# A change to a kernel

A Trainium2 kernel in Tile for eight cores. Each change is traced through the code before it is run; then its result is given, and at the end why.

## The reference

~~~python
import numpy as np
import jax
import jax.numpy as jnp
def _softmax(x, axis=-1):
    return jax.nn.softmax(x, axis=axis)
def _gelu(x):
    return jax.nn.gelu(x, approximate=True)
def _silu(x):
    return jax.nn.silu(x)
def _sigmoid(x):
    return jax.nn.sigmoid(x)
def _layernorm(x, axis=-1, eps=1e-05):
    m = jnp.mean(x, axis=axis, keepdims=True)
    v = jnp.var(x, axis=axis, keepdims=True)
    return (x - m) / jnp.sqrt(v + eps)
def _scatter_add(tgt, idx, src, axis=0):
    return tgt.at[idx].add(src)
def _segment_sum(src, seg, n):
    return jax.ops.segment_sum(src, seg, n)
kernel_name = 'mk_seq_postln_d1_jaxref_r4_0ffbc5'
def setup_float32(seed: int=0):
    np.random.seed(seed)
    _w = jnp.asarray
    def _L0_attn_setup():
        import math
        import jax, jax.numpy as jnp
        import numpy as np
        NUM_HEAD = 16
        EMB = 512
        HEAD_DIM = EMB // NUM_HEAD
        B, T = (2, 512)
        def get_slopes(n):
            start = 2 ** (-2 ** (-(math.log2(n) - 3)))
            return np.array([start * start ** i for i in range(n)], dtype=np.float32)
        key = jax.random.key(0)
        ks = jax.random.split(key, 5)
        x = jax.random.normal(ks[0], (B, T, EMB), jnp.float32)
        def w(k, scale=0.02):
            return jax.random.normal(k, (EMB, EMB), jnp.float32) * scale
        return {'x': x, 'Wq': w(ks[1]), 'bq': jnp.zeros((EMB,), jnp.float32), 'Wk': w(ks[2]), 'bk': jnp.zeros((EMB,), jnp.float32), 'Wv': w(ks[3]), 'bv': jnp.zeros((EMB,), jnp.float32), 'Wo': w(ks[4], scale=0.02 / math.sqrt(24)), 'bo': jnp.zeros((EMB,), jnp.float32)}
    _L0_attn_in = _L0_attn_setup()
    def _L0_ffn_setup():
        import jax, jax.numpy as jnp
        import numpy as np
        D_MODEL = 512
        D_FF = 2048
        N_EXPERTS = 4
        B, S = (2, 512)
        key = jax.random.key(0)
        ks = jax.random.split(key, 6)
        scale = 0.02
        return {'hidden_states': jax.random.normal(ks[0], (B, S, D_MODEL), dtype=jnp.float32), 'Wr': jax.random.normal(ks[1], (D_MODEL, N_EXPERTS), dtype=jnp.float32) * scale, 'br': jnp.zeros((N_EXPERTS,), dtype=jnp.float32), 'Wg': jax.random.normal(ks[2], (N_EXPERTS, D_MODEL, D_FF), dtype=jnp.float32) * scale, 'Wu': jax.random.normal(ks[3], (N_EXPERTS, D_MODEL, D_FF), dtype=jnp.float32) * scale, 'Wd': jax.random.normal(ks[4], (N_EXPERTS, D_FF, D_MODEL), dtype=jnp.float32) * scale}
    _L0_ffn_in = _L0_ffn_setup()
    _d = {'L0_attn_x': _L0_attn_in['x'], 'L0_attn_Wq': _L0_attn_in['Wq'], 'L0_attn_bq': _L0_attn_in['bq'], 'L0_attn_Wk': _L0_attn_in['Wk'], 'L0_attn_bk': _L0_attn_in['bk'], 'L0_attn_Wv': _L0_attn_in['Wv'], 'L0_attn_bv': _L0_attn_in['bv'], 'L0_attn_Wo': _L0_attn_in['Wo'], 'L0_attn_bo': _L0_attn_in['bo'], 'L0_ffn_Wr': _L0_ffn_in['Wr'], 'L0_ffn_br': _L0_ffn_in['br'], 'L0_ffn_Wg': _L0_ffn_in['Wg'], 'L0_ffn_Wu': _L0_ffn_in['Wu'], 'L0_ffn_Wd': _L0_ffn_in['Wd']}
    _x0 = _d['L0_attn_x']
    _d['L0_attn_x'] = jax.random.normal(jax.random.fold_in(jax.random.key(0), 1), (4, 512, 512), dtype=_x0.dtype)
    del _x0
    return _d
def reference_float32(L0_attn_x, L0_attn_Wq, L0_attn_bq, L0_attn_Wk, L0_attn_bk, L0_attn_Wv, L0_attn_bv, L0_attn_Wo, L0_attn_bo, L0_ffn_Wr, L0_ffn_br, L0_ffn_Wg, L0_ffn_Wu, L0_ffn_Wd):
    def _L0_attn_ref(x, Wq, bq, Wk, bk, Wv, bv, Wo, bo):
        import math
        import jax, jax.numpy as jnp
        import numpy as np
        NUM_HEAD = 16
        EMB = 512
        HEAD_DIM = EMB // NUM_HEAD
        B, T = (2, 512)
        def get_slopes(n):
            start = 2 ** (-2 ** (-(math.log2(n) - 3)))
            return np.array([start * start ** i for i in range(n)], dtype=np.float32)
        Bx, Tx, C = x.shape
        slopes = jnp.asarray(get_slopes(NUM_HEAD))
        def split_heads(y):
            return y.reshape(Bx, Tx, NUM_HEAD, HEAD_DIM).transpose(0, 2, 1, 3)
        q = split_heads(x @ Wq + bq)
        k = split_heads(x @ Wk + bk)
        v = split_heads(x @ Wv + bv)
        attn = jnp.einsum('bhqd,bhkd->bhqk', q, k) / jnp.sqrt(jnp.float32(HEAD_DIM))
        alibi = -slopes[:, None, None] * (Tx - 1 - jnp.arange(Tx, dtype=jnp.float32))[None, None, :]
        attn = attn + alibi
        causal = jnp.tril(jnp.ones((Tx, Tx), dtype=bool))[None, None]
        attn = jnp.where(causal, attn, jnp.finfo(jnp.float32).min)
        p = jax.nn.softmax(attn, axis=-1)
        out = jnp.einsum('bhqk,bhkd->bhqd', p, v).transpose(0, 2, 1, 3).reshape(Bx, Tx, C)
        return out @ Wo + bo
    def _L0_ffn_ref(hidden_states, Wr, br, Wg, Wu, Wd):
        import jax, jax.numpy as jnp
        import numpy as np
        D_MODEL = 512
        D_FF = 2048
        N_EXPERTS = 4
        B, S = (2, 512)
        b, s, d = hidden_states.shape
        x = hidden_states.reshape(-1, d)
        logits = x @ Wr + br
        probs = jax.nn.softmax(logits, axis=-1)
        top_w, top_idx = jax.lax.top_k(probs, 1)
        g = jnp.einsum('td,edf->tef', x, Wg)
        u = jnp.einsum('td,edf->tef', x, Wu)
        h = jax.nn.silu(g) * u
        y = jnp.einsum('tef,efd->ted', h, Wd)
        sel = jnp.take_along_axis(y, top_idx[:, :, None], axis=1)[:, 0]
        out = sel * top_w
        return out.reshape(b, s, d)
    x = L0_attn_x
    x = _layernorm(x + _L0_attn_ref(x, L0_attn_Wq, L0_attn_bq, L0_attn_Wk, L0_attn_bk, L0_attn_Wv, L0_attn_bv, L0_attn_Wo, L0_attn_bo), axis=-1)
    x = _layernorm(x + _L0_ffn_ref(x, L0_ffn_Wr, L0_ffn_br, L0_ffn_Wg, L0_ffn_Wu, L0_ffn_Wd), axis=-1)
    return x
_drawn_inputs = setup_float32
def setup_float32(seed=0):
    import zlib
    import numpy as np
    out = dict(_drawn_inputs(seed))
    spreads = {'L0_attn_bq': (0.0, 0.8),
     'L0_attn_bk': (0.0, 0.8),
     'L0_attn_bv': (0.0, 0.8),
     'L0_attn_bo': (0.0, 0.1),
     'L0_ffn_br': (0.0, 0.394)}
    factors = {'L0_attn_Wq': 8.0, 'L0_attn_Wk': 8.0, 'L0_attn_Wv': 4.601, 'L0_attn_Wo': 3.733}
    for name, (base, spread) in spreads.items():
        noise = np.random.default_rng([zlib.crc32(name.encode()), seed]).standard_normal(out[name].shape)
        drawn = base * np.exp(spread * noise) if base else spread * noise
        out[name] = jnp.asarray(drawn.astype(out[name].dtype))
    for name, factor in factors.items():
        out[name] = (out[name] * factor).astype(out[name].dtype)
    return out
def setup_inputs():
    return {k: jnp.asarray(v).astype(jnp.bfloat16) for k, v in setup_float32(0).items()}
def reference(**inputs):
    out = reference_float32(**{k: v.astype(jnp.float32) for k, v in inputs.items()})
    return jax.tree.map(lambda v: v.astype(jnp.bfloat16), out)
~~~

## The kernel

This version passes the check below.

~~~python
import math
import numpy as np
import ml_dtypes
import concourse.bass as bass
from concourse import mybir
from concourse.libnrt import (
    PhysicalAddress,
    get_dma_mask_from_physical,
    logical_to_physical_core_id,
)
from concourse.kernels.custom_comms.operand import DstId, remote_transfer
BF = mybir.dt.bfloat16
F32 = mybir.dt.float32
I32 = mybir.dt.int32
I16 = mybir.dt.int16
ALU = mybir.AluOpType
ACTF = mybir.ActivationFunctionType
AX = mybir.AxisListType
NEG = -1e30
FILL = (0, 0, 0, 0)
SLOPES = np.array([2.0 ** (-0.5 * (h + 1)) for h in range(16)], dtype=np.float32)
def input_shard_spec():
    return {
        "L0_attn_x": (("core_a", "core_b"), None, None),
        "L0_ffn_Wg": (None, None, "hbm"),
        "L0_ffn_Wu": (None, None, "hbm"),
        "L0_ffn_Wd": (None, "hbm", None),
    }
def _tile_of(c, t):
    return c if t == 0 else 3 - c
def _consts():
    base = np.zeros((2, 128, 768), np.float32)
    kaug = np.zeros((2, 128, 512), np.float32)
    p = np.arange(128)
    cm = np.zeros((2, 128, 256), np.float32)
    for c in range(2):
        order = [c, 1 - c, 3 - c, 2 + c]
        kpos = np.concatenate([t * 128 + p for t in order])
        for t, off, nk in ((0, 0, 256), (1, 256, 512)):
            q = _tile_of(c, t) * 128 + p
            k = kpos[:nk] if t == 0 else kpos.reshape(4, 128)[[0, 2, 1, 3]].reshape(-1)
            base[c, :, off : off + nk] = np.where(
                k[None, :] <= q[:, None], (k[None, :] - 256).astype(np.float32), NEG
            )
        ma = np.zeros(512)
        mb = np.zeros(512)
        if c == 0:
            ma[128:256] = NEG
        else:
            mb[384:512] = NEG
        for j in range(4):
            for r, v in enumerate((kpos - 256.0, np.ones(512), ma, mb)):
                kaug[c, 32 * j + r] = v
    tri = (p[:, None] < p[None, :]).astype(np.float32)
    e0 = np.zeros((128, 128))
    e0[0] = 1.0
    e01 = np.zeros((128, 128))
    e01[0:2] = 1.0
    offr = np.zeros((128, 8))
    offr[0] = np.tile([0.0, -512.0, 512.0, -1024.0], 2)
    offr[1] = np.tile([0.0, 1.0, 0.0, 1.0], 2)
    cst = np.concatenate([tri, np.ones((128, 128)), NEG * (p[:, None] > p[None, :]), e0, e01, offr], axis=1)
    fc = np.zeros((128, 64), np.float32)
    fc[:, 0:8] = np.tile([4.0, 3.0, 2.0, 1.0], 2)
    fc[:, 16:24] = np.tile([1.0, -1.0, 1.0, -1.0], 2)
    fc[:, 48] = -0.5
    for g in range(4):
        fc[:, 49 + g] = 1.0 / (math.sqrt(32.0) * SLOPES[4 * g + p // 32])
    fc[:, 24:32] = 128.0 * np.arange(8)[None, :] + p[:, None]
    iota = np.tile(np.arange(1024, dtype=np.int16)[None, :], (128, 1))
    b = ml_dtypes.bfloat16
    return base.astype(b), kaug.astype(b), cst.astype(b), fc, iota
def _phys(arm, r):
    return logical_to_physical_core_id(arm.logical - arm.logical % 8 + r, arm.node_id_4, trn_type="TRN2")
def _send(tcc, arm, jobs):
    transfers = []
    for r, mask, sem, src, dst in jobs:
        ph = _phys(arm, r)
        pa = PhysicalAddress.from_phys(ph)
        m = get_dma_mask_from_physical(arm.pa.phys, ph) & mask
        transfers.append(
            remote_transfer(
                dst_ids=[DstId(rid=pa.rid, pnc=pa.pnc)],
                dma_engine_mask=m,
                remote_sem=sem.sem,
                src=src,
                dst=dst,
            )
        )
    tcc.remote_dma_fused(transfers)
def kernel(tc, ins, outs):
    nc = tc.nc
    out = outs[0]
    x = ins["L0_attn_x"]
    Pool = mybir.EngineType.Pool
    ALL8 = [list(range(8))]
    d = {k.replace("L0_attn_", "").replace("L0_ffn_", ""): v for k, v in ins.items()}
    base_np, kaug_np, cst_np, fc_np, iota_np = _consts()
    base_d = nc.inline_tensor(base_np, name="c_base")
    kaug_d = nc.inline_tensor(kaug_np, name="c_kaug")
    ident_d = nc.inline_tensor(np.eye(128).astype(ml_dtypes.bfloat16), name="c_ident")
    cst_d = nc.inline_tensor(cst_np, name="c_cst")
    fc_d = nc.inline_tensor(fc_np, name="c_fc")
    iota_d = nc.inline_tensor(iota_np, name="c_iota")
    with tc.sbuf_pool(name="sb", bufs=1) as sb, tc.sbuf_pool(name="wk", bufs=2) as wk, tc.psum_pool(
        name="ps", bufs=1
    ) as ps, tc.manual_schedule(engines={mybir.EngineType.PE, mybir.EngineType.Activation, mybir.EngineType.DVE, mybir.EngineType.SP}):
        def S(shape, dt, name, tag=None):
            return sb.tile(shape, dt, name=name, tag=tag or name)
        rings = {}
        for tag, n in (("s", 2), ("t", 4), ("o", 2)):
            rings[tag] = [ps.tile([128, 512], F32, name=f"bank_{tag}{i}", tag=f"bank_{tag}{i}") for i in range(n)]
        def P(tag, dt=F32):
            bank = rings[tag].pop(0)
            rings[tag].append(bank)
            return bank if dt == F32 else bank[:].bitcast(BF)
        zt = S([128, 512], BF, "zt")
        nc.vector.memset(zt[:], 0.0)
        brow = S([128, 1032], BF, "brow")
        nc.vector.memset(brow[:], 0.0)
        def warm(n):
            for _ in range(n):
                bank = P("t")
                nc.tensor.matmul(bank[:], lhsT=zt[:, 0:128], rhs=zt[:], start=True, stop=True)
        for bank in rings["s"] + rings["o"] + rings["t"]:
            nc.tensor.matmul(bank[:], lhsT=zt[:, 0:128], rhs=zt[:], start=True, stop=True)
        ident_t = S([128, 128], BF, "ident")
        nc.scalar.dma_start(out=ident_t[:], in_=ident_d[:, :])
        ident = ident_t[:]
        wkk = S([128, 4, 512], BF, "wkk")
        nc.scalar.dma_start(out=wkk[:], in_=d["Wk"].rearrange("(k p) n -> p k n", p=128))
        wr = S([128, 4, 4], BF, "wr")
        pid_sp = nc.sync.partition_id()
        c = pid_sp % 2
        first_sp = pid_sp == 0
        xs = S([128, 2, 512], BF, "xs")
        for i, tl in enumerate((c, 3 - c)):
            nc.sync.dma_start(out=xs[:, i, :], in_=x[0, bass.ds(tl * 128, 128), :])
        bqk = S([128, 2, 4], BF, "bqk")
        nc.sync.dma_start(out=bqk[:, 1, :], in_=d["bk"].rearrange("(g p) -> p g", p=128))
        nc.sync.dma_start(out=bqk[:, 0, :], in_=d["bq"].rearrange("(g p) -> p g", p=128))
        fcs = S([128, 64], F32, "fcs")
        nc.scalar.dma_start(out=fcs[:], in_=fc_d[:, :])
        wq = S([128, 4, 512], BF, "wq")
        nc.sync.dma_start(out=wq[:], in_=d["Wq"].rearrange("(k p) n -> p k n", p=128))
        base = S([128, 768], BF, "base")
        nc.sync.dma_start(out=base[:], in_=base_d[bass.ds(c, 1), :, :].rearrange("o p n -> (o p) n"))
        wv = S([128, 4, 512], BF, "wv")
        nc.sync.dma_start(out=wv[:], in_=d["Wv"].rearrange("(k p) n -> p k n", p=128))
        cst = S([128, 648], BF, "cst")
        nc.sync.dma_start(out=cst[:], in_=cst_d[:, :])
        nc.gpsimd.dma_start(out=brow[0:1, 0:512], in_=d["bv"].rearrange("(o n) -> o n", o=1))
        qaugt = S([128, 4, 2, 128], BF, "qaugt")
        qaugm = [qaugt[:, g] for g in range(4)]
        kaug = S([128, 512], BF, "kaug")
        nc.sync.dma_start(out=kaug[:], in_=kaug_d[bass.ds(c, 1), :, :].rearrange("o p n -> (o p) n"))
        nc.gpsimd.dma_start(out=brow[0:1, 512:1024], in_=d["bo"].rearrange("(o n) -> o n", o=1))
        for i in range(2):
            nc.gpsimd.dma_start(
                out=brow[0:1, 1024 + 4 * i : 1028 + 4 * i], in_=d["br"].rearrange("(o n) -> o n", o=1)
            )
        nc.sync.dma_start(out=wr[:], in_=d["Wr"].rearrange("(k p) n -> p k n", p=128))
        KO = S([128, 4, 256], BF, "KO")
        KP = S([128, 4, 256], BF, "KP")
        XO = S([128, 2, 512], BF, "XO")
        gate = S([1, 64], BF, "gate")
        wo = S([128, 4, 512], BF, "wo")
        iota = S([128, 1024], I16, "iota")
        wg, wu, wd = [], [], []
        for e in range(4):
            wgu = S([128, 2, 4, 1024], BF, f"wgu{e}")
            wg.append(wgu[:, 0])
            wu.append(wgu[:, 1])
            wd.append(S([128, 8, 512], BF, f"wd{e}"))
        def load_gu(r, hf):
            for e in (2 * r, 2 * r + 1):
                for w, src in ((wg[e], d["Wg"]), (wu[e], d["Wu"])):
                    nc.sync.dma_start(
                        out=w[:, :, 512 * hf : 512 * hf + 512],
                        in_=src[e, :, 512 * hf : 512 * hf + 512].rearrange("(k p) n -> p k n", p=128),
                    )
        def load_d(r):
            for e in (2 * r, 2 * r + 1):
                nc.sync.dma_start(out=wd[e][:], in_=d["Wd"][e].rearrange("(f p) n -> p f n", p=128))
        def load_first():
            nc.sync.dma_start(out=gate[0:1, 0:32], in_=VP[0:1, 0, 0, 0:32])
            nc.sync.dma_start(out=wo[:], in_=d["Wo"].rearrange("(k p) n -> p k n", p=128))
            nc.sync.dma_start(out=iota[:], in_=iota_d[:, :])
            load_gu(0, 0)
            load_gu(1, 0)
            load_gu(0, 1)
        def load_second():
            nc.sync.dma_start(out=gate[0:1, 32:64], in_=XO[0:1, 0, 0:32])
            load_gu(1, 1)
            load_d(0)
            load_d(1)
        tri = cst[:, 0:128]
        ones = cst[:, 128:256]
        msk = cst[:, 256:384]
        e0 = cst[:, 384:512]
        e01 = cst[:, 512:640]
        offr = cst[:, 640:648]
        QTz = [S([128, 4, 256], BF, f"QTz{g}") for g in range(4)]
        for g in range(4):
            nc.vector.memset(QTz[g][:].rearrange("p j n -> p (j n)"), 0.0)
        nc.vector.memset(qaugt[:].rearrange("p g t n -> p (g t n)"), 0.0)
        nc.vector.memset(qaugt[:].rearrange("p g t (j n) -> p (g t j) n", n=32)[:, :, 0:1], 1.0)
        for t in range(2):
            nc.vector.memset(
                qaugt[:, :, t, :].rearrange("p g (j n) -> p g j n", n=32)[:, :, :, 2 + t : 3 + t], 1.0
            )
        bf32 = S([128, 2, 4], F32, "bf32")
        nc.vector.tensor_copy(out=bf32[:, 1, :], in_=bqk[:, 1, :])
        nc.vector.tensor_tensor(out=bf32[:, 0, :], in0=bqk[:, 0, :], in1=fcs[:, 49:53], op=ALU.mult)
        VO = S([128, 2, 16, 33], BF, "VO")
        VP = S([128, 2, 16, 33], BF, "VP")
        nc.vector.memset(VO[:, :, :, 32:33], 1.0)
        xT = S([128, 4, 256], BF, "xT")
        for half in range(2):
            pt = P("o", BF)
            for q in range(4):
                k, i = 2 * half + q // 2, q % 2
                nc.tensor.transpose(pt[:, 128 * q : 128 * q + 128], xs[:, i, 128 * k : 128 * k + 128], ident)
            dst = xT[:, 2 * half : 2 * half + 2, :].rearrange("p k n -> p (k n)")
            if half == 0:
                nc.scalar.copy(out=dst, in_=pt[:, 0:512])
            else:
                nc.vector.tensor_copy(out=dst, in_=pt[:, 0:512])
        QT = [S([128, 256], BF, f"QT{g}") for g in range(4)]
        def kblk(g, sl):
            return (KP if sl % 2 else KO)[:, g, 128 * (sl // 2) : 128 * (sl // 2) + 128]
        def vblk(sl, h):
            return (VP if sl % 2 else VO)[:, sl // 2, h, :]
        def kproj(g):
            pk = P("t")
            for k in range(4):
                nc.tensor.matmul(
                    pk[:, 0:256], lhsT=wkk[:, k, 128 * g : 128 * g + 128], rhs=xT[:, k, :], start=k == 0, stop=k == 3
                )
            if g % 2 == 0:
                nc.scalar.activation(
                    out=KO[:, g, :], in_=pk[:, 0:256], func=ACTF.Identity, bias=bf32[:, 1, g : g + 1], scale=1.0
                )
            else:
                nc.vector.tensor_scalar(
                    out=KO[:, g, :], in0=pk[:, 0:256], scalar1=bf32[:, 1, g : g + 1], scalar2=None, op0=ALU.add
                )
        def qproj(g):
            pq = P("t")
            for k in range(4):
                nc.tensor.matmul(
                    pq[:, 0:256], lhsT=wq[:, k, 128 * g : 128 * g + 128], rhs=xT[:, k, :], start=k == 0, stop=k == 3
                )
            qb = bf32[:, 0, g : g + 1]
            qs = fcs[:, 49 + g : 50 + g]
            if g == 0:
                nc.vector.tensor_scalar(
                    out=QT[g][:], in0=pq[:, 0:256], scalar1=qs, scalar2=qb, op0=ALU.mult, op1=ALU.add
                )
                for j in range(4):
                    r = slice(32 * j, 32 * j + 32)
                    if j < 2:
                        nc.scalar.activation(
                            out=QTz[g][r, j, :], in_=pq[r, 0:256], func=ACTF.Identity, bias=bf32[r, 0, g : g + 1],
                            scale=fcs[r, 49 + g : 50 + g],
                        )
                    else:
                        nc.vector.tensor_copy(out=QTz[g][r, j, :], in_=QT[g][r, :])
            else:
                nc.scalar.activation(out=QT[g][:], in_=pq[:, 0:256], func=ACTF.Identity, bias=qb, scale=qs)
                for j in range(4):
                    r = slice(32 * j, 32 * j + 32)
                    nc.gpsimd.tensor_copy(out=QTz[g][r, j, :], in_=QT[g][r, :])
        def vproj(i):
            pv = P("t")
            for k in range(4):
                nc.tensor.matmul(
                    pv[:], lhsT=xT[:, k, 128 * i : 128 * i + 128], rhs=wv[:, k, :], start=k == 0, stop=False
                )
            nc.tensor.matmul(pv[:], lhsT=e0, rhs=brow[:, 0:512], start=False, stop=True)
            nc.scalar.copy(out=VO[:, i, :, 0:32], in_=pv[:].rearrange("p (h e) -> p h e", e=32))
        def smax(g, j, t):
            n, o = ((256, 0), (512, 256))[t]
            r = slice(32 * j, 32 * j + 32)
            pa = P("s")
            q = slice(128 * t, 128 * t + 128)
            m = n // 2
            lh = QTz[g][:, j, q]
            if FILL[g] and t == 0:
                nc.tensor.matmul(
                    pa[:, 0 : FILL[g]], lhsT=zt[:, 0:128], rhs=zt[:, 0 : FILL[g]], start=True, stop=True
                )
            for n2, kk in enumerate((KO, KP)):
                rh = kk[:, g, 0:m]
                nc.tensor.matmul(pa[:, m * n2 : m * n2 + m], lhsT=lh, rhs=rh, start=n2 == 0, stop=n2 == 1)
            junk = wk.tile([128, 512], BF, name="junk", tag="junk", bufs=4)
            nc.vector.tensor_tensor_reduce(
                out=junk[:, 0:n], in0=pa[:, 0:n], in1=base[:, o : o + n], scale=-1.0,
                scalar=3e38, op0=ALU.add, op1=ALU.min, accum_out=qaugm[g][:, t, 32 * j + 1 : 32 * j + 2],
            )
        qa = [None] * 4
        def augT(g):
            pt = P("o", BF)
            for t in range(2):
                nc.tensor.transpose(pt[:, 128 * t : 128 * t + 128], qaugm[g][:, t, :], ident)
            qa[g] = S([128, 256], BF, f"qa{g}")
            if g == 3:
                nc.vector.tensor_copy(out=qa[g][:], in_=pt[:, 0:256])
            else:
                nc.scalar.copy(out=qa[g][:], in_=pt[:, 0:256])
        EX = {}
        def expo(g, u):
            banks = [P("t") for _ in range(4)]
            for b2 in range(2):
                bl = 2 * u + b2
                kb = slice(128 * bl, 128 * bl + 128)
                w = 256 if u == 0 else 128
                qs = slice(256 - w, 256)
                for src, lh in ((QT[g], kblk(g, bl)), (qa[g], kaug[:, kb])):
                    for j in range(4):
                        r = slice(32 * j, 32 * j + 32)
                        nc.tensor.matmul(
                            banks[j][:, w * b2 : w * b2 + w], lhsT=lh[r], rhs=src[r, qs],
                            start=(b2 == 0 and src is QT[g]), stop=False,
                        )
            for j in range(4):
                nc.tensor.matmul(banks[j][:, 0:128], lhsT=ident, rhs=msk, start=False, stop=True)
            for j in range(4):
                n = 512 if u == 0 else 256
                e = wk.tile([128, n], BF, name=f"e{u}", tag=f"e{u}", bufs=8)
                nc.scalar.activation(out=e[:], in_=banks[j][:, 0:n], func=ACTF.Exp, scale=float(SLOPES[4 * g + j]))
                EX[g, u, j] = e
        OT = S([128, 4, 2, 128], BF, "OT")
        ON = {}
        def pv(g, ts=(0, 1)):
            po = P("o")
            pov = po[:, 0:264].rearrange("p (t j e) -> p t j e", t=2, e=33)
            for j in range(4):
                h = 4 * g + j
                e0, e1 = EX[g, 0, j], EX[g, 1, j]
                parts = (
                    ((e0[:, 0:128], 0), (e0[:, 256:384], 1)),
                    ((e0[:, 128:256], 0), (e0[:, 384:512], 1), (e1[:, 0:128], 2), (e1[:, 128:256], 3)),
                )
                for t in ts:
                    for n, (lh, bl) in enumerate(parts[t]):
                        nc.tensor.matmul(
                            pov[:, t, j, :], lhsT=lh, rhs=vblk(bl, h), start=n == 0, stop=n == len(parts[t]) - 1
                        )
            w = slice(ts[0], ts[-1] + 1)
            n = len(ts)
            rec = wk.tile([128, 2, 4, 1], F32, name="rec", tag="rec")
            nc.vector.reciprocal(out=rec[:, w], in_=pov[:, w, :, 32:33])
            on = wk.tile([128, 2, 4, 32], BF, name="on", tag="on")
            nc.vector.tensor_tensor(
                out=on[:, w], in0=pov[:, w, :, 0:32], in1=rec[:, w].to_broadcast([128, n, 4, 32]), op=ALU.mult
            )
            ON[g] = on
        def pvB(g, ts=(0, 1)):
            on = ON[g]
            pt = P("o", BF)
            for t in ts:
                nc.tensor.transpose(
                    pt[:, 128 * t : 128 * t + 128], on[:, t].rearrange("p j e -> p (j e)"), ident
                )
            a, b = 128 * ts[0], 128 * ts[-1] + 128
            dst = OT[:, g].rearrange("p t n -> p (t n)")[:, a:b]
            if g < 2:
                nc.scalar.copy(out=dst, in_=pt[:, a:b])
            else:
                nc.vector.tensor_copy(out=dst, in_=pt[:, a:b])
        pw = {}
        def wo_part(gs, last=False, ts=(0, 1)):
            for t in ts:
                if t not in pw:
                    pw[t] = P("s")
                    nc.tensor.matmul(pw[t][:], lhsT=e0, rhs=brow[:, 512:1024], start=True, stop=False)
                    nc.tensor.matmul(pw[t][:], lhsT=ident, rhs=xs[:, t, :], start=False, stop=False)
                for g in gs:
                    nc.tensor.matmul(
                        pw[t][:], lhsT=OT[:, g, t, :], rhs=wo[:, g, :], start=False, stop=last and g == gs[-1]
                    )
        def inter(g, **others):
            for i in range(8):
                smax(g, i // 2, i % 2)
                for f in others.get(f"u{i}", ()):
                    f()
        L = lambda f, *a: (lambda: f(*a))
        s_all, t_all, o_all = list(rings["s"]), list(rings["t"]), list(rings["o"])
        rings["s"] = s_all + [o_all[1]]
        rings["o"] = [o_all[0]]
        t5 = []
        with tc.collective(
            replica_groups=ALL8, shared_outs=[KP[:], VP[:]], sems=3, alternate_barrier_sems=True
        ) as cc:
            for h2 in range(2):
                kproj(2 * h2)
                kproj(2 * h2 + 1)
                hs = slice(2 * h2, 2 * h2 + 2)
                for arm in tc.SwitchCoreId([Pool], n=512):
                    rank = arm.logical % 8
                    _send(cc, arm, [(rank ^ 1, 0xFFFF, cc.sems[h2], KO[:, hs], KP[:, hs])])
            cc.wait_inc(cc.sems[0], 16, acquire=[KP[:, 0:2]])
            cc.wait_inc(cc.sems[1], 16, acquire=[KP[:, 2:4]])
            qproj(0)
            def send_v():
                for arm in tc.SwitchCoreId([Pool], n=512):
                    rank = arm.logical % 8
                    _send(cc, arm, [(rank ^ 1, 0xFFFF, cc.sems[2], VO[:], VP[:])])
                cc.wait_inc(cc.sems[2], 16, acquire=[VP[:]])
            inter(0, u1=[L(qproj, 1)], u3=[L(vproj, 0)], u5=[L(qproj, 2)])
            inter(
                1, u0=[L(vproj, 1), send_v], u2=[L(augT, 0), lambda: rings["t"].extend(t5)],
                u3=[L(expo, 0, 0)], u5=[L(qproj, 3)],
            )
        load_first()
        for g in (2, 3):
            inter(
                g, u1=[L(expo, g - 2, 1)], u2=[L(augT, g - 1)], u4=[L(expo, g - 1, 0)], u5=[L(pv, g - 2)],
                u7=[L(pvB, g - 2)],
            )
        expo(2, 1)
        rings["s"], rings["t"], rings["o"] = s_all, t_all, o_all
        augT(3)
        pv(2)
        expo(3, 0)
        pvB(2)
        wo_part([0, 1])
        expo(3, 1)
        pv(3, (0,))
        wo_part([2])
        pvB(3, (0,))
        pv(3, (1,))
        warm(1)
        wo_part([3], True, (0,))
        def lst(r):
            st = wk.tile([128, 6], F32, name="st", tag="st")
            nc.vector.bn_stats(out=st[:], in_=r)
            return st
        def lrs(st):
            mv = wk.tile([128, 2], F32, name="mv", tag="mv")
            rs = wk.tile([128, 2], F32, name="rs", tag="rs")
            nc.vector.bn_aggr(out=mv[:], in_=st[:])
            nc.vector.tensor_scalar(out=rs[:, 1:2], in0=mv[:, 1:2], scalar1=1e-5, scalar2=None, op0=ALU.add)
            nc.gpsimd.tensor_tensor(out=rs[:, 0:1], in0=rs[:, 1:2], in1=fcs[:, 48:49], op=ALU.pow)
            return mv, rs
        def lapply(dst, r, mv, rs):
            nc.vector.tensor_scalar(
                out=dst, in0=r, scalar1=mv[:, 0:1], scalar2=rs[:, 0:1], op0=ALU.subtract, op1=ALU.mult
            )
        def lapply_act(dst, r, mv, rs):
            nb = wk.tile([128, 1], F32, name="nb", tag="nb")
            nc.vector.scalar_tensor_tensor(
                out=nb[:], in0=mv[:, 0:1], scalar=-1.0, in1=rs[:, 0:1], op0=ALU.mult, op1=ALU.mult
            )
            nc.scalar.activation(out=dst, in_=r, func=ACTF.Identity, bias=nb[:], scale=rs[:, 0:1])
        first_act = nc.scalar.partition_id() == 0
        x1 = S([128, 2, 512], BF, "x1")
        stA = lst(pw[0][:])
        pvB(3, (1,))
        warm(1)
        mrA = lrs(stA)
        wo_part([3], True, (1,))
        stB = lst(pw[1][:])
        warm(5)
        mx = S([128, 4, 1], F32, "mx")
        nmx = S([128, 2, 1], F32, "nmx")
        sc = S([128, 4, 4], F32, "sc")
        sm = S([128, 4, 1], F32, "sm")
        oh = S([128, 4, 4], F32, "oh")
        ohs = S([128, 4, 4], BF, "ohs")
        pj = S([128, 4, 4], F32, "pj")
        ps_ = S([128, 4, 1], F32, "ps_")
        ex = S([128, 2, 4], F32, "ex")
        tw = S([128, 2, 1], F32, "tw")
        cnt = S([1, 4], I32, "cnt")
        Pm = [S([128, 4, 512], BF, f"Pm{r}") for r in range(2)]
        XT = S([128, 4, 4, 128], BF, "XT", "wq")
        XPs = [x1[:, 0, :], x1[:, 1, :], XO[:, 0, :], XO[:, 1, :]]
        pl = P("o")
        pr = P("o")
        def ra(i, act):
            pt = P("t", BF)
            for k in range(4):
                nc.tensor.transpose(pt[:, 128 * k : 128 * k + 128], XPs[i][:, 128 * k : 128 * k + 128], ident)
            dst = XT[:, i].rearrange("p k n -> p (k n)")
            if act:
                nc.scalar.copy(out=dst, in_=pt[:, 0:512])
            else:
                nc.vector.tensor_copy(out=dst, in_=pt[:, 0:512])
        def rl(i):
            o = pl[:, 4 * i : 4 * i + 4]
            nc.tensor.matmul(o, lhsT=e0, rhs=brow[:, 1024:1028], start=True, stop=False)
            for k in range(4):
                nc.tensor.matmul(o, lhsT=XT[:, i, k, :], rhs=wr[:, k, :], start=False, stop=k == 3)
        def rb(*ii):
            plv = pl[:, 0:16].rearrange("p (i e) -> p i e", e=4)
            w = slice(ii[0], ii[-1] + 1)
            n = len(ii)
            nc.vector.tensor_reduce(out=mx[:, w], in_=plv[:, w], axis=AX.X, op=ALU.max)
            for i in ii:
                nc.vector.scalar_tensor_tensor(
                    out=sc[:, i, :], in0=plv[:, i, :], scalar=mx[:, i], in1=fcs[:, 0:4], op0=ALU.is_equal, op1=ALU.mult
                )
            nc.vector.tensor_reduce(out=sm[:, w], in_=sc[:, w], axis=AX.X, op=ALU.max)
            nc.vector.tensor_tensor(
                out=ohs[:, w], in0=sc[:, w], in1=sm[:, w].to_broadcast([128, n, 4]), op=ALU.is_equal
            )
            for i in ii:
                nc.vector.scalar_tensor_tensor(
                    out=oh[:, i, :], in0=sc[:, i, :], scalar=sm[:, i], in1=fcs[:, 16:20], op0=ALU.is_equal, op1=ALU.mult
                )
            for i in ii:
                if i < 2:
                    nc.vector.tensor_scalar(out=nmx[:, i], in0=mx[:, i], scalar1=-1.0, scalar2=None, op0=ALU.mult)
        def rc(i):
            o = pr[:, 4 * i : 4 * i + 4]
            nc.tensor.matmul(o, lhsT=e01, rhs=offr[:, 0:4], start=True, stop=False)
            for i2 in range(i):
                nc.tensor.matmul(o, lhsT=ones, rhs=ohs[:, i2, :], start=False, stop=False)
            nc.tensor.matmul(o, lhsT=tri, rhs=ohs[:, i, :], start=False, stop=True)
        def rd(i):
            nc.vector.tensor_tensor_reduce(
                out=pj[:, i, :], in0=pr[:, 4 * i : 4 * i + 4], in1=oh[:, i, :], scale=1.0, scalar=0.0,
                op0=ALU.mult, op1=ALU.add, accum_out=ps_[:, i],
            )
        def rp(i, r):
            nc.vector.tensor_scalar(
                out=Pm[r][:, i, :], in0=iota[:, 512 * r : 512 * r + 512], scalar1=ps_[:, i], scalar2=None,
                op0=ALU.is_equal,
            )
        with tc.collective(replica_groups=ALL8, shared_outs=[XO[:]], sems=2, alternate_barrier_sems=True) as cc:
            def send_x1(t):
                for arm in tc.SwitchCoreId([Pool], n=512):
                    rank = arm.logical % 8
                    _send(cc, arm, [(rank ^ 1, 0xFFFF, cc.sems[t], x1[:, t], XO[:, t])])
            lapply_act(x1[:, 0, :], pw[0][:], *mrA)
            send_x1(0)
            mrB = lrs(stB)
            lapply(x1[:, 1, :], pw[1][:], *mrB)
            send_x1(1)
            for t in range(2):
                cc.wait_inc(cc.sems[t], 16, acquire=[XO[:, t]])
        ra(0, True)
        ra(1, True)
        warm(1)
        rl(0)
        rl(1)
        rb(0, 1)
        warm(2)
        ra(2, True)
        rc(0)
        rc(1)
        rd(0)
        rd(1)
        rl(2)
        rp(0, 0)
        warm(1)
        rb(2)
        ra(3, True)
        for i in range(2):
            nc.scalar.activation(
                out=ex[:, i, :], in_=pl[:, 4 * i : 4 * i + 4], func=ACTF.Exp, bias=nmx[:, i], accum_out=tw[:, i]
            )
        dum = S([128, 1], F32, "dum")
        nc.scalar.activation(out=dum[:], in_=fcs[:, 48:49], func=ACTF.Silu)
        load_second()
        warm(1)
        rc(2)
        rl(3)
        rp(1, 0)
        rd(2)
        rb(3)
        warm(3)
        pc = P("t")
        for i in range(4):
            nc.tensor.matmul(pc[:, 0:4], lhsT=ones, rhs=ohs[:, i, :], start=i == 0, stop=i == 3)
        rc(3)
        rp(2, 0)
        nc.vector.tensor_scalar(out=cnt[:], in0=pc[0:1, 0:4], scalar1=1.0, scalar2=None, op0=ALU.max)
        rd(3)
        rp(3, 0)
        psh = S([128, 4, 1], BF, "psh")
        psl = S([128, 4, 1], BF, "psl")
        nc.vector.tensor_copy(out=psh[:], in_=ps_[:])
        nc.vector.tensor_tensor(out=psl[:], in0=ps_[:], in1=psh[:], op=ALU.subtract)
        for i in range(4):
            rp(i, 1)
        nc.vector.reciprocal(out=tw[:], in_=tw[:])
        warm(3)
        srs = {}
        def load_counts(*es):
            ns = [
                nc.values_load(
                    cnt[0:1, e : e + 1], engines=(mybir.EngineType.PE,), min_val=1, max_val=512,
                    skip_runtime_bounds_check_because="a count of at most 512 tokens, clamped to at least 1",
                )
                for e in es
            ]
            for e in es:
                srs[e] = nc.tensor.shape_register(e)
            nc.tensor.move_shape(
                [srs[e] for e in es], [[(1 if e % 2 == 0 else -1, n)] for e, n in zip(es, ns)]
            )
        def view(ap, e):
            v = ap[:, 0:512] if e % 2 == 0 else ap[:, 511::-1]
            return v.shape_from_register(srs[e])
        PTt = [S([128, 2, 512], BF, f"PT{b}", f"QTz{b}") for b in range(4)]
        PT = [PTt[b // 2][:, b % 2, :] for b in range(8)]
        Xs = [[S([128, 512], BF, f"Xs{r}{k}", None) for k in range(4)] for r in range(2)]
        Y = [[None] * 4, [None] * 4]
        YS = [None, None]
        H = [[None] * 8, [None] * 8]
        def permute(r):
            for k in range(4):
                px = P("s" if k < 2 else "o")
                for e in (2 * r, 2 * r + 1):
                    for i in range(4):
                        nc.tensor.matmul(
                            view(px, e),
                            lhsT=XPs[i][:, 128 * k : 128 * k + 128],
                            rhs=view(Pm[r][:, i, :], e),
                            start=i == 0,
                            stop=i == 3,
                        )
                if k % 2 == 0:
                    nc.scalar.copy(out=Xs[r][k][:], in_=px[:])
                else:
                    nc.vector.tensor_copy(out=Xs[r][k][:], in_=px[:])
        posr = S([128, 512], I16, "posr")
        def pos_rows():
            pz = P("o")
            for i in range(4):
                for n, part in enumerate((psh, psl)):
                    nc.tensor.matmul(
                        pz[:, 128 * i : 128 * i + 128], lhsT=part[:, i].to_broadcast([128, 128]), rhs=ident,
                        start=n == 0, stop=n == 1,
                    )
            nc.vector.tensor_copy(out=posr[:], in_=pz[:])
        def ptrans(r, b):
            n = 4 * r + b
            nc.vector.tensor_scalar(
                out=PT[n], in0=posr[:], scalar1=fcs[:, 24 + n : 25 + n], scalar2=None, op0=ALU.is_equal
            )
        def gu(r, f):
            pg = P("s")
            pu = P("t")
            for e in (2 * r, 2 * r + 1):
                for pp, w in ((pg, wg[e]), (pu, wu[e])):
                    for k in range(4):
                        nc.tensor.matmul(
                            view(pp, e), lhsT=w[:, k, 128 * f : 128 * f + 128], rhs=view(Xs[r][k], e),
                            start=k == 0, stop=k == 3,
                        )
            sg = wk.tile([128, 512], BF, name="sg", tag="sg")
            nc.scalar.activation(out=sg[:], in_=pg[:], func=ACTF.Silu)
            H[r][f] = wk.tile([128, 512], BF, name="H", tag=f"e{1 - r}", bufs=8)
            nc.vector.tensor_tensor(out=H[r][f][:], in0=pu[:], in1=sg[:], op=ALU.mult)
        Yt = [
            [S([128, 2, 512], BF, f"Y{r}{h2}", f"Y0{h2}" if r == 0 else ("KO", "KP")[h2]) for h2 in range(2)]
            for r in range(2)
        ]
        def down(r, qs=range(4)):
            for q in qs:
                py = P("o")
                for e in (2 * r, 2 * r + 1):
                    for f in range(8):
                        nc.tensor.matmul(
                            view(py, e), lhsT=wd[e][:, f, 128 * q : 128 * q + 128], rhs=view(H[r][f], e),
                            start=f == 0, stop=f == 7,
                        )
                Y[r][q] = Yt[r][q // 2][:, q % 2, :]
                if q % 2 == 0:
                    nc.scalar.copy(out=Y[r][q], in_=py[:])
                else:
                    nc.vector.tensor_copy(out=Y[r][q], in_=py[:])
        def ytrans(r):
            YS[r] = S([128, 4, 512], BF, f"YS{r}", f"Pm{r}")
            for b in range(4):
                pt = P("s" if b < 2 else "o", BF)
                for q in range(4):
                    nc.tensor.transpose(
                        pt[:, 128 * q : 128 * q + 128], Y[r][q][:, 128 * b : 128 * b + 128], ident
                    )
                if b % 2 == 0:
                    nc.scalar.copy(out=YS[r][:, b, :], in_=pt[:, 0:512])
                else:
                    nc.vector.tensor_copy(out=YS[r][:, b, :], in_=pt[:, 0:512])
        load_counts(0, 1)
        permute(0)
        load_counts(2, 3)
        permute(1)
        pos_rows()
        for f2 in range(0, 8, 2):
            for r in range(2):
                for f in (f2, f2 + 1):
                    gu(r, f)
                    ptrans(r, f // 2) if f % 2 else None
        Z = S([128, 2, 4, 2, 512], BF, "Z", "wgu0")
        nc.gpsimd.memset(Z[:].rearrange("p a b i n -> p (a b i n)").bitcast(F32), 0.0)
        down(0)
        down(1, (0,))
        ytrans(0)
        down(1, (1, 2, 3))
        up = {}
        def unperm_a(i):
            up[i] = P("t")
            for b in range(4):
                nc.tensor.matmul(
                    up[i][:], lhsT=PT[b][:, 128 * i : 128 * i + 128], rhs=YS[0][:, b, :], start=b == 0, stop=False
                )
        unperm_a(2)
        unperm_a(0)
        ytrans(1)
        unperm_a(3)
        ysend = S([128, 2, 512], BF, "ysend", "xs")
        R = S([128, 2, 512], BF, "R", "wv")
        u0 = S([128, 2, 512], F32, "u0", "wkk")
        fin = S([128, 2, 512], BF, "fin")
        def unperm(i):
            for b in range(4):
                nc.tensor.matmul(
                    up[i][:], lhsT=PT[4 + b][:, 128 * i : 128 * i + 128], rhs=YS[1][:, b, :],
                    start=False, stop=b == 3,
                )
            if i >= 2:
                nc.scalar.copy(out=ysend[:, i - 2, :], in_=up[i][:])
        def own(i):
            nc.vector.scalar_tensor_tensor(
                out=u0[:, i, :], in0=up[i][:], scalar=tw[:, i], in1=x1[:, i, :], op0=ALU.mult, op1=ALU.add
            )
        with tc.collective(replica_groups=ALL8, shared_outs=[R[:]], sems=2, alternate_barrier_sems=True) as cc:
            for t in range(2):
                unperm(2 + t)
                for arm in tc.SwitchCoreId([Pool], n=512):
                    rank = arm.logical % 8
                    _send(cc, arm, [(rank ^ 1, 0xFFFF, cc.sems[t], ysend[:, t], R[:, t])])
                if t == 0:
                    unperm(0)
                    own(0)
            unperm_a(1)
            unperm(1)
            for t in range(2):
                cc.wait_inc(cc.sems[t], 16, acquire=[R[:, t]])
        with tc.collective(replica_groups=ALL8, shared_outs=[Z[:]], sems=4, alternate_barrier_sems=True) as cc:
            rt = [wk.tile([128, 512], F32, name=f"r{t}", tag=f"r{t}", bufs=1) for t in range(2)]
            def resid(t):
                nc.vector.scalar_tensor_tensor(
                    out=rt[t][:], in0=R[:, t, :], scalar=tw[:, t], in1=u0[:, t, :], op0=ALU.mult, op1=ALU.add
                )
            def send_z(t):
                for arm in tc.SwitchCoreId([Pool], n=512):
                    rank = arm.logical % 8
                    b, c_ = rank // 2, rank % 2
                    dst = Z[:, t, b, c_ if t == 0 else 1 - c_, :]
                    _send(cc, arm, [(0, 0xFFFF, cc.sems[2 * t + b // 2], fin[:, t], dst)])
            def wait_z(t):
                for arm in tc.SwitchCoreId([Pool], n=512):
                    if arm.logical % 8 == 0:
                        for bb in range(2):
                            cc.wait_inc(
                                cc.sems[2 * t + bb], 64 if bb == 0 else 32, acquire=[Z[:, t, 2 * bb : 2 * bb + 2]]
                            )
            def outs_z(t):
                for b in range(4):
                    eng, first = ((nc.sync, first_sp), (nc.scalar, first_act))[b % 2]
                    eng.dma_start(
                        out=out[b, 256 * t : 256 * t + 256, :].rearrange("(i p) n -> p i n", p=128),
                        in_=Z[:, t, b],
                        cond=first,
                    )
            resid(0)
            m0 = lrs(lst(rt[0][:]))
            own(1)
            lapply(fin[:, 0, :], rt[0][:], *m0)
            send_z(0)
            resid(1)
            m1 = lrs(lst(rt[1][:]))
            lapply(fin[:, 1, :], rt[1][:], *m1)
            wait_z(0)
            outs_z(0)
            send_z(1)
            wait_z(1)
        outs_z(1)
~~~

## The check

Each version is built for the chip and then run in the instruction-level simulator with its race detector on. The run must end, and the outputs must be finite and agree with the reference within bounds. A version can fail by a data race, a semaphore race, a deadlock, NaN or inf, wrong values, a read of memory that it has not written, or a refusal by the build. The simulator fills memory that was never written with NaN and refuses most reads of bytes that still belong to an earlier tile. Tile gives a tile its slot at its first write; tiles of one tag take their slots in the order in which the code first writes them, while other ready work may be reordered; a deadlock over slots is found when the kernel is built.

## Change 1, to the kernel above

~~~diff
--- before.py
+++ after.py
@@ -309,20 +309,22 @@
             else:
                 nc.scalar.copy(out=qa[g][:], in_=pt[:, 0:256])
         EX = {}
-        def expo(g, u):
-            banks = [P("t") for _ in range(4)]
+        def expo_qk(g, u, banks, which):
+            w = 256 if u == 0 else 128
+            qs = slice(256 - w, 256)
             for b2 in range(2):
                 bl = 2 * u + b2
                 kb = slice(128 * bl, 128 * bl + 128)
-                w = 256 if u == 0 else 128
-                qs = slice(256 - w, 256)
-                for src, lh in ((QT[g], kblk(g, bl)), (qa[g], kaug[:, kb])):
+                pairs = {"q": (QT[g], kblk(g, bl)), "a": (qa[g], kaug[:, kb])}
+                for n in which:
+                    src, lh = pairs[n]
                     for j in range(4):
                         r = slice(32 * j, 32 * j + 32)
                         nc.tensor.matmul(
                             banks[j][:, w * b2 : w * b2 + w], lhsT=lh[r], rhs=src[r, qs],
-                            start=(b2 == 0 and src is QT[g]), stop=False,
+                            start=(b2 == 0 and n == "q"), stop=False,
                         )
+        def expo_end(g, u, banks):
             for j in range(4):
                 nc.tensor.matmul(banks[j][:, 0:128], lhsT=ident, rhs=msk, start=False, stop=True)
             for j in range(4):
@@ -330,10 +332,14 @@
                 e = wk.tile([128, n], BF, name=f"e{u}", tag=f"e{u}", bufs=8)
                 nc.scalar.activation(out=e[:], in_=banks[j][:, 0:n], func=ACTF.Exp, scale=float(SLOPES[4 * g + j]))
                 EX[g, u, j] = e
+        def expo(g, u, banks=None):
+            banks = banks or [P("t") for _ in range(4)]
+            expo_qk(g, u, banks, "qa")
+            expo_end(g, u, banks)
         OT = S([128, 4, 2, 128], BF, "OT")
         ON = {}
-        def pv(g, ts=(0, 1)):
-            po = P("o")
+        def pv(g, ts=(0, 1), po=None):
+            po = po or P("o")
             pov = po[:, 0:264].rearrange("p (t j e) -> p t j e", t=2, e=33)
             for j in range(4):
                 h = 4 * g + j
@@ -355,13 +361,13 @@
             nc.vector.tensor_tensor(
                 out=on[:, w], in0=pov[:, w, :, 0:32], in1=rec[:, w].to_broadcast([128, n, 4, 32]), op=ALU.mult
             )
-            ON[g] = on
-        def pvB(g, ts=(0, 1)):
-            on = ON[g]
-            pt = P("o", BF)
+            for t in ts:
+                ON[g, t] = on
+        def pvB(g, ts=(0, 1), pt=None):
+            pt = P("o", BF) if pt is None else pt[:].bitcast(BF)
             for t in ts:
                 nc.tensor.transpose(
-                    pt[:, 128 * t : 128 * t + 128], on[:, t].rearrange("p j e -> p (j e)"), ident
+                    pt[:, 128 * t : 128 * t + 128], ON[g, t][:, t].rearrange("p j e -> p (j e)"), ident
                 )
             a, b = 128 * ts[0], 128 * ts[-1] + 128
             dst = OT[:, g].rearrange("p t n -> p (t n)")[:, a:b]
@@ -369,17 +375,6 @@
                 nc.scalar.copy(out=dst, in_=pt[:, a:b])
             else:
                 nc.vector.tensor_copy(out=dst, in_=pt[:, a:b])
-        pw = {}
-        def wo_part(gs, last=False, ts=(0, 1)):
-            for t in ts:
-                if t not in pw:
-                    pw[t] = P("s")
-                    nc.tensor.matmul(pw[t][:], lhsT=e0, rhs=brow[:, 512:1024], start=True, stop=False)
-                    nc.tensor.matmul(pw[t][:], lhsT=ident, rhs=xs[:, t, :], start=False, stop=False)
-                for g in gs:
-                    nc.tensor.matmul(
-                        pw[t][:], lhsT=OT[:, g, t, :], rhs=wo[:, g, :], start=False, stop=last and g == gs[-1]
-                    )
         def inter(g, **others):
             for i in range(8):
                 smax(g, i // 2, i % 2)
@@ -420,19 +415,39 @@
                 u7=[L(pvB, g - 2)],
             )
         expo(2, 1)
+        augT(3)
         rings["s"], rings["t"], rings["o"] = s_all, t_all, o_all
-        augT(3)
-        pv(2)
-        expo(3, 0)
-        pvB(2)
-        wo_part([0, 1])
-        expo(3, 1)
-        pv(3, (0,))
-        wo_part([2])
-        pvB(3, (0,))
-        pv(3, (1,))
-        warm(1)
-        wo_part([3], True, (0,))
+        s0, s1 = s_all
+        o0, o1 = o_all
+        t0, t1, t2, t3 = t_all
+        b30 = [s0, s1, o1, t0]
+        expo_qk(3, 0, b30, "q")
+        expo_qk(3, 0, b30, "a")
+        expo_end(3, 0, b30)
+        expo(3, 1, [t1, t2, t3, o0])
+        pv(2, po=s0)
+        pw = {0: s1, 1: o1}
+        def wo_start(t):
+            nc.tensor.matmul(pw[t][:], lhsT=e0, rhs=brow[:, 512:1024], start=True, stop=False)
+            nc.tensor.matmul(pw[t][:], lhsT=ident, rhs=xs[:, t, :], start=False, stop=False)
+        def wo_mm(t, *gs):
+            for g in gs:
+                nc.tensor.matmul(pw[t][:], lhsT=OT[:, g, t, :], rhs=wo[:, g, :], start=False, stop=g == 3)
+        wo_start(0)
+        wo_mm(0, 0)
+        wo_start(1)
+        pvB(2, pt=t0)
+        pv(3, (0,), po=s0)
+        wo_mm(0, 1)
+        wo_mm(1, 0)
+        pv(3, (1,), po=t1)
+        pvB(3, (0,), pt=t2)
+        wo_mm(0, 2)
+        wo_mm(1, 1)
+        wo_mm(0, 3)
+        pvB(3, (1,), pt=t3)
+        wo_mm(1, 2)
+        wo_mm(1, 3)
         def lst(r):
             st = wk.tile([128, 6], F32, name="st", tag="st")
             nc.vector.bn_stats(out=st[:], in_=r)
@@ -457,10 +472,7 @@
         first_act = nc.scalar.partition_id() == 0
         x1 = S([128, 2, 512], BF, "x1")
         stA = lst(pw[0][:])
-        pvB(3, (1,))
-        warm(1)
         mrA = lrs(stA)
-        wo_part([3], True, (1,))
         stB = lst(pw[1][:])
         warm(5)
         mx = S([128, 4, 1], F32, "mx")
@@ -558,16 +570,16 @@
         warm(1)
         rb(2)
         ra(3, True)
-        for i in range(2):
-            nc.scalar.activation(
-                out=ex[:, i, :], in_=pl[:, 4 * i : 4 * i + 4], func=ACTF.Exp, bias=nmx[:, i], accum_out=tw[:, i]
-            )
-        dum = S([128, 1], F32, "dum")
-        nc.scalar.activation(out=dum[:], in_=fcs[:, 48:49], func=ACTF.Silu)
         load_second()
         warm(1)
         rc(2)
         rl(3)
+        for i in range(2):
+            nc.scalar.activation(
+                out=ex[:, i, :], in_=pl[:, 4 * i : 4 * i + 4], func=ACTF.Exp, bias=nmx[:, i], accum_out=tw[:, i]
+            )
+        dum = S([128, 1], F32, "dum")
+        nc.scalar.activation(out=dum[:], in_=fcs[:, 48:49], func=ACTF.Silu)
         rp(1, 0)
         rd(2)
         rb(3)
@@ -698,10 +710,10 @@
                     ptrans(r, f // 2) if f % 2 else None
         Z = S([128, 2, 4, 2, 512], BF, "Z", "wgu0")
         nc.gpsimd.memset(Z[:].rearrange("p a b i n -> p (a b i n)").bitcast(F32), 0.0)
-        down(0)
-        down(1, (0,))
+        for r, q in ((0, 0), (1, 0), (0, 1), (0, 2), (1, 1), (0, 3), (1, 2)):
+            down(r, (q,))
         ytrans(0)
-        down(1, (1, 2, 3))
+        down(1, (3,))
         up = {}
         def unperm_a(i):
             up[i] = P("t")
~~~

### Trace

1. The diff, in order.
 - `expo` splits into `expo_qk(g, u, banks, which)` and `expo_end`, with an optional bank list.
 - `pv` takes `po`, `pvB` takes `pt`, and `ON` is keyed by `(g, t)`.
 - `wo_part` goes.
 - The attention tail names its banks: `b30 = [s0, s1, o1, t0]`, then `[t1, t2, t3, o0]`, and `pw = {0: s1, 1: o1}`. `augT(3)` moves before the ring restore.
 - Two late `wo_part` calls, one `pvB` and two `warm(1)` go.
 - The two Exp activations that write `tw`, and the Silu on `dum`, move after `rl(3)`.
 - The `down` calls are interleaved over r, with `ytrans(0)` before `down(1, (3,))`.

2. Accumulation flags in `expo_qk`. Does splitting "q" from "a" lose a partial sum? For `expo_qk(3, 0, b30, "q")`, w=256. At b2=0, start=True on columns 0:256 clears the bank's bits and overwrites. At b2=1, start=False on 256:512 finds clear bits and overwrites. The "a" pass then adds at 0:256 and 256:512, where all bits are set. `expo_end` adds the mask at 0:128 with stop. The Trainium skill's PSUM page says `first_mm` clears the whole 2 KiB bank's bits, not its data, and only one start is issued per bank here. For u=1, w=128 and "qa" iterates q then a as before. At b2=1, q overwrites clear bits and a adds. The sums match.

3. Row tiles. The matmul for j uses partitions 32j to 32j+31 and bank `banks[j]`. Can two row tiles meet in one bank? b30 has four different banks, and so has `[t1, t2, t3, o0]`. Each bank sees only its own j until the full-row mask matmul, as the old loop had it. No bank gains a second row tile.

4. Who still holds the banks in b30? s0, s1 and o1 served `smax`, whose DVE reductions into `qaugm` precede `augT(3)`. t0 was one of the four banks of `expo(2, 1)`, read by an Exp issued earlier. All are ordinary tiles allocated once, so every WAR on them is tracked and gets a wait. `augT(3)` runs with `rings["o"] = [o0]`, so it transposes into o0. Its DVE copy into `qa[3]` comes before `expo(3, 1)` writes o0 as j=3. `qa[3]` exists before `pairs` evaluates it.

5. Slots of e0 and e1, 8 buffers each. Does the earlier `expo(3, 0)` wait on something behind it? Writes 1-8 are EX[0] and EX[1]. EX[2,0] takes the slots of EX[0,0], freed by `pv(0)` in inter(2). EX[3,0] takes those of EX[1,0], read last by `pv(1)` at u5 of inter(3), already issued. EX[3,1] needs EX[1,1], read last by the same `pv(1)`. `pv(2)` now comes after both, but it holds only EX[2,*]: 4 + 4 = 8 live per tag. No circular wait forms.

6. Tail banks by hand. `pv(2, po=s0)`: s0's Exp read (j=0) was issued before. `wo_start(0)` opens s1 after Exp j=1; `wo_start(1)` opens o1 after Exp j=2. `pvB(2, pt=t0)` writes bf16 columns 0:256 after Exp j=3 and copies them. `pv(3, (0,), po=s0)` follows the reciprocal and multiply of `pv(2)`. `pv(3, (1,), po=t1)`, `pvB` on t2 and `pvB` on t3 follow the Exps of group (3,1). Nothing writes s1 or o1 between their opening and their last matmul, so the open groups are undisturbed.

7. Does each Wo sum get every term once? t=0: bias, residual, then g=0, 1, 2, 3. t=1: bias, residual, then 0, 1, 2, 3. `OT[:, 2]` comes from `pvB(2)` before `wo_mm(0, 2)`. `OT[:, 3, 0]` comes from `pvB(3, (0,))` before `wo_mm(0, 3)`, and `OT[:, 3, 1]` from `pvB(3, (1,))` before `wo_mm(1, 3)`. stop falls on g=3. `e0` in `wo_start` is the outer slice of `cst`, since the tile of that name is local to `pv`. The sum is complete.

8. `ON` and the `on` tag, 2 buffers. `pv(2)` stores `ON[2,0]` and `ON[2,1]`; `pv(3,(0,))` stores `ON[3,0]`, `pv(3,(1,))` stores `ON[3,1]`. The third tile needs the slot of the first, read last by the transposes of `pvB(2)`, issued before. `ON[3,0]` stays in its own slot until `pvB(3, (0,))`, and its half t=0 was written. `ON[3,1]` has half t=1 written. `po or P("o")` asks a tile for its truth value; nothing printed makes a tile false, and a wrong fallback would take a ring bank instead.

9. Ring positions afterwards. No `P("o")` occurs between the restore and `pl`, so pl=o0 and pr=o1. Is `pw[1]`=o1 still needed when pr is written? `lapply(x1[:, 1, :], pw[1][:], ...)` on DVE is issued inside the collective; `rc(0)`, the first write of pr, comes after `rb(0, 1)`. The tile's tracking orders the write after that read. `warm` and `ra` take only t banks; s1 is next taken by `permute`.

10. Moved Exps. They read `pl[:, 0:8]` after `rl(2)` and `rl(3)` wrote columns 8:12 and 12:16 with start=True. Does that destroy columns 0:8? The clear touches bits, not bytes, so the logits stay. Those groups are closed and nothing accumulates onto them again. `nmx` was written by `rb(0, 1)`; `tw` is first read by `reciprocal` much later. ACT reading beside PE or DVE in the bank is serialised by the bank tracker. `rb(3)` on DVE also stands behind `rl(3)`.

11. `down` order: (0,0), (1,0), (0,1), (0,2), (1,1), (0,3), (1,2), then (1,3). `ytrans(0)` needs Y[0][0..3], all set by the sixth call. `ytrans(1)` comes after (1,3). Every H tile was written in the gu loop, and the four shape registers were loaded earlier and already alternate there. The Y tags each gain no tile, and the o ring still alternates with copies between. `YS[0]` takes tag Pm0, last read in `permute(0)`. The four `unperm_a` calls still get four distinct t banks.

12. Removed names: no call to `wo_part` or plain `ON[g]` is left. The removed warms held no waits anything relied on. Semaphores, sends and collectives are untouched.

13. Weighing: no fault found. The riskiest new access is pr sharing o1 with `pw[1]`, closed by the issue of `lapply` before `rc(0)` and the tracked read on that tile. Next is the split accumulation in b30, closed by `start=(b2 == 0 and n == "q")`. The forecast is a pass.

Verdict before the run: it passes the check (chance of passing: 90 in 100).

### Result

The version passed the check.

## Why change 1 passed

A near version gave wrong values:

~~~text
AssertionError: relative error 2.832324e-01 > 2e-2
assert 0.2832323739810567 < 0.02
~~~

From that version to this one:

~~~diff
--- before.py
+++ after.py
@@ -362,11 +362,11 @@
                 out=on[:, w], in0=pov[:, w, :, 0:32], in1=rec[:, w].to_broadcast([128, n, 4, 32]), op=ALU.mult
             )
-            ON[g] = on
+            for t in ts:
+                ON[g, t] = on
         def pvB(g, ts=(0, 1), pt=None):
-            on = ON[g]
             pt = P("o", BF) if pt is None else pt[:].bitcast(BF)
             for t in ts:
                 nc.tensor.transpose(
-                    pt[:, 128 * t : 128 * t + 128], on[:, t].rearrange("p j e -> p (j e)"), ident
+                    pt[:, 128 * t : 128 * t + 128], ON[g, t][:, t].rearrange("p j e -> p (j e)"), ident
                 )
             a, b = 128 * ts[0], 128 * ts[-1] + 128
~~~

The easiest place to break was the half-token attention of group 3. The new tail calls `pv(3, (0,), po=s0)`, then `pv(3, (1,), po=t1)`, and only then `pvB(3, (0,), pt=t2)`. Each `pv` makes its own `on` tile and writes only half `w`. The line `ON[g, t] = on`, with the read `ON[g, t][:, t]`, lets the first `pvB` find the tile of the first `pv`. Five `on` tiles share two slots, so the fifth takes the third's. That third tile's transposes, in `pvB(2, pt=t0)`, come earlier, and the fourth tile keeps its bytes.

The near version stores `ON[g] = on`. Its second `pv(3, ...)` replaces the entry, so `pvB(3, (0,), pt=t2)` transposes half 0 of a tile in which only half 1 was written. Those bytes are likely the half that `pv(2)` left in the slot: group 2's heads instead of group 3's. They are finite, which fits the message, "relative error 2.832324e-01 > 2e-2", with no NaN; why the stale read was not refused is not shown. The deciding rule comes from the code: a Python dictionary entry names the last tile stored under its key.

On a chip. No chip run of this version is shown, and a pass in the simulator leaves that open.

The trace in hindsight. The forecast was right. Step 8 decided it: it follows `ON[3,0]` and `ON[3,1]` to separate tiles and counts the two slots. It does not say that the old key would have failed. Step 13 leaves this place out and ranks the `pr` and `pw[1]` sharing of o1 first. Step 8's "nothing printed makes a tile false" rests on unseen behaviour of the tile's truth value; the pass shows the version works, though not by itself which bank `po or P("o")` took. The pass settles, for the checker, the doubts over the early release of o1, the split accumulation in `b30` and the moved Exps.

To carry over. When a change moves the second call of a helper ahead of the consumer of the first, check that the table holding the results has a separate key for each call, and that the pool's slots keep the first tile until it is read.
